# A change to a kernel

A Trainium2 kernel in raw Bass. Each change is traced through the code before it is run; then its result is given, and at the end why.

## The inputs

From the reference program:

~~~python
kernel_name = 'mk_gps_d1_gnn_r8_096f5d'
~~~

The reference program's inputs, by name, type and shape:

~~~text
x: float32 [1250, 512]
src: int32 [40000]
dst: int32 [40000]
L0_gnn_gate_W: float32 [512, 4]
L0_gnn_gate_b: float32 [4]
L0_gnn_Wl: float32 [4, 2, 512, 512]
L0_gnn_bl: float32 [4, 2, 512]
L0_gnn_Wr: float32 [4, 2, 512, 512]
L0_mix_ln1_g: float32 [2, 512]
L0_mix_ln1_b: float32 [2, 512]
L0_mix_ln2_g: float32 [2, 512]
L0_mix_ln2_b: float32 [2, 512]
L0_mix_Wq: float32 [2, 512, 512]
L0_mix_bq: float32 [2, 512]
L0_mix_Wk: float32 [2, 512, 512]
L0_mix_bk: float32 [2, 512]
L0_mix_Wv: float32 [2, 512, 512]
L0_mix_bv: float32 [2, 512]
L0_mix_Wo: float32 [2, 512, 512]
L0_mix_bo: float32 [2, 512]
L0_mix_proj: float32 [2, 256, 64]
L0_mix_W1: float32 [2, 512, 2048]
L0_mix_b1: float32 [2, 2048]
L0_mix_W2: float32 [2, 2048, 512]
L0_mix_b2: float32 [2, 512]
~~~

## The kernel

This version passes the check below. Parts that the changes do not touch are left out, as marked.

~~~python
from contextlib import ExitStack
import numpy as np
import concourse.bass as bass
from concourse import mybir
F32 = mybir.dt.float32
F32R = mybir.dt.float32r
F16 = mybir.dt.float16
BF16 = mybir.dt.bfloat16
I32 = mybir.dt.int32
ACT = mybir.ActivationFunctionType
ALU = mybir.AluOpType
X = mybir.AxisListType.X
MAX_REDUCE = bass.bass_isa.ReduceOp.max
N, D, E = 1250, 512, 40000
T = 10
P = N // T
# ... lines 17 to 30 left out
SPAN = 2 * P
PIECES = N // SPAN
assert BANKS * DG == SPAN
R = 2 * B
# ... lines 35 to 37 left out
DEPTH, HEADS, DH, M = 2, 8, 64, 256
PAIRS = HEADS // 2
VW = DH + 1
# ... lines 41 to 43 left out
NORM = float(DH) ** -0.25
# ... lines 45 to 51 left out
def tile(t):
    return slice(t * P, (t + 1) * P)
def emit_norm_stats(nc, vec, act_done, std_ready, seen, src, st, mv, rstd, std):
    for t in range(T):
        last = nc.vector.bn_stats(st[:, t, :], src[:, t, :])
    vec.drain()
    for t in range(T):
        last = nc.vector.bn_aggr(mv[:, t, :], st[:, t, :])
# ... lines 60 to 63 left out
def stage_normalise_and_index(nc, m, x, src, dst, xn_dram):
    with ExitStack() as ctx:
        def sb(name, shape, dt=F32):
            return ctx.enter_context(nc.sbuf_tensor(name, shape, dt))
# ... lines 68 to 111 left out
        with nc.Block() as block:
# ... lines 113 to 136 left out
            def _(act):
# ... lines 138 to 140 left out
                for t in range(T):
                    act.wait_ge(xn_turned, t + 1)
                    nc.scalar.activation(m.xnT[:, :, tile(t)],
                                         m.ps[:, t % 4, 0:D // 128 * P].rearrange("p (k n) -> p k n", k=K),
                                         ACT.Copy).then_inc(xnT_copied, 1)
            @block.vector
            def _(vec):
# ... lines 148 to 160 left out
                nc.vector.tensor_reduce(chunk_min[:], edge_f[:, 1], X, ALU.min)
                nc.vector.tensor_reduce(chunk_max[:], edge_f[:, 1], X, ALU.max)
# ... lines 163 to 168 left out
                nc.vector.tensor_reduce(step_of[:], step_f[:], X, ALU.add)
# ... lines 170 to 181 left out
                for n in range(2):
                    nc.vector.tensor_reduce(ends[:, n, :], cand[:, n].rearrange("p q g -> p g q"), X, ALU.max)\
                        .then_inc(ends_local, 1) if n else \
                        nc.vector.tensor_reduce(ends[:, n, :], cand[:, n].rearrange("p q g -> p g q"), X, ALU.max)
# ... lines 186 to 235 left out
def stage_count_edges(nc, m):
    LO, STEPS = (1 << LO_BITS) - 1, (1 << STEPS_BITS) - 1
    with ExitStack() as ctx:
        def sb(name, shape, dt):
            return ctx.enter_context(nc.sbuf_tensor(name, shape, dt))
# ... lines 241 to 259 left out
        with nc.Block() as block:
# ... lines 261 to 311 left out
            def _(act):
# ... lines 313 to 321 left out
                with act.Fori(0, NG // BANKS) as turn:
                    for bank in range(BANKS):
# ... lines 324 to 326 left out
                        nc.scalar.activation(m.adjT[:, bass.ds(turn, 1), :, bank * DG:(bank + 1) * DG].rearrange("p o s d -> p (o s) d"),
                                             m.ps[0:P, bank, 0:GW].rearrange("p (d s) -> p s d", s=T),
                                             ACT.Copy).then_inc(banks_free, 1)
def stage_gates_and_first_sum(nc, m, gate_W, gate_b, adj_dram, Wl, Wr):
    with ExitStack() as ctx:
        def sb(name, shape, dt=F32):
            return ctx.enter_context(nc.sbuf_tensor(name, shape, dt))
# ... lines 334 to 365 left out
        with nc.Block() as block:
            @block.sync
            def _(sp):
                sp.dma_start(gw[:], gate_W.rearrange("(k p) e -> p k e", p=128)).then_inc(gate_loaded, 16)
                sp.dma_start(gb[:], gate_b.partition_broadcast(P)).then_inc(gate_loaded, 16)
                for n in range(PIECES):
# ... lines 372 to 374 left out
                sp.wait_ge(adj_stored, 16 * PIECES)
# ... lines 376 to 403 left out
            def _(act):
                for k in range(K):
                    nc.scalar.activation(m.parts[:, XN, 0, k, :], m.xnT[:, k, :], ACT.Copy).then_inc(xn_high, 1)
                act.wait_ge(gate_shifted, 1)
                nc.scalar.activation(lg[:], lg[:], ACT.Exp).then_inc(gate_exp, 1)
                for n, (f, (c0, cn)) in enumerate(SUMS):
                    act.wait_ge(mean_ready, n + 1)
                    nc.scalar.activation(m.parts[:, MEAN, 0, f, c0:c0 + cn], mean[:, n % 2, 0:cn], ACT.Copy).then_inc(mean_high, 1)
# ... lines 412 to 421 left out
            def _(vec):
                nc.vector.tensor_reduce(deg_part[:].rearrange("p (q d) -> p q d", d=SPAN), m.adjT[:].rearrange("p q s d -> p q d s"), X, ALU.add)\
# ... lines 424 to 429 left out
                nc.vector.tensor_reduce(top[:], lg[:], X, ALU.max)
# ... lines 431 to 446 left out
                for i, (d0, dn) in enumerate(CHUNKS):
                    nc.vector.tensor_reduce(top_chunk[:, i:i + 1], m.ps[0:1, i, 0:dn], X, ALU.max)
                vec.drain()
                nc.vector.tensor_reduce(top_all[:], top_chunk[:], X, ALU.max)
                vec.drain()
                nc.vector.tensor_copy(m.top_degree[:], top_all[:])
                def gates_and_ranks():
                    vec.wait_ge(gate_exp, 1)
                    nc.vector.tensor_reduce(total[:], lg[:], X, ALU.add)
# ... lines 456 to 485 left out
def stage_experts(nc, m, x, Wl, bl, Wr, xn_dram, adj_dram, g_dram, u_dram, gnn_dram):
# ... lines 487 to 491 left out
    with ExitStack() as ctx:
        def sb(name, shape, dt=F32):
            return ctx.enter_context(nc.sbuf_tensor(name, shape, dt))
# ... lines 495 to 517 left out
        adj = place("adj", [P, PIECES, T, SPAN], F32R, m.at_parts)
# ... lines 519 to 540 left out
        adj_loaded, x_loaded = [sem(f"adj_loaded{n}") for n in range(PIECES)], [sem(f"x_loaded{n}") for n in range(PIECES)]
# ... lines 542 to 546 left out
        with nc.Block() as block:
            @block.sync
            def _(sp):
# ... lines 550 to 560 left out
                def load_counts(n):
                    sp.dma_start(adj[:, n].bitcast(F32), adj_dram[n]).then_inc(adj_loaded[n], 16)
                def load_g(e, t):
                    n = e * T + t
                    if n >= G_RING:
                        sp.wait_ge(g_low, n - G_RING + 1)
                    sp.dma_start(g_in[:, n % G_RING], g_dram[e, t]).then_inc(g_loaded[n % G_RING], 16)
                def load_u(e, t):
                    n = e * T + t
                    if n >= U_RING:
                        sp.wait_ge(out_added, n - U_RING + 1)
                    sp.dma_start(u_in[:, n % U_RING], u_dram[e, t]).then_inc(u_loaded[n % U_RING], 16)
                for e in range(EXPERTS):
                    sp.dma_start(bl1_rows[e * K:(e + 1) * K, :], bl[e, 0].rearrange("(k p) -> k p", p=128)).then_inc(bl1_loaded, 16)
                load_block(2)
                load_block(3)
                for e in range(EXPERTS):
                    if e:
                        sp.wait_ge(bl2_used, e)
                    sp.dma_start(bl2[:], bl[e, 1].partition_broadcast(P)).then_inc(bl2_loaded, 16)
                    if e < LAST:
                        load_block(4 * e + 4)
                        load_block(4 * e + 5)
                    store(e, 0)
                    if e == LAST:
                        sp.wait_ge(h_summed, EXPERTS * HN)
                        for n in range(2):
                            sp.wait_ge(g_stored[n], 16 * (T // 2) + 16)
                        for t in range(G_RING):
                            load_g(0, t)
                    store(e, 1)
                    if e < LAST:
                        load_block(4 * e + 6)
                        load_block(4 * e + 7)
                    else:
                        load_counts(0)
                        for t in range(G_RING, T):
                            load_g(0, t)
                    store(e, 2)
                for n in range(2):
                    sp.wait_ge(g_stored[n], 16 * (EXPERTS * T // 2) + 16)
                    sp.wait_ge(u_stored[n], 16 * (EXPERTS * T // 2) + 16)
                for e in range(EXPERTS):
                    if e == LAST:
                        sp.wait_ge(out_summed, LAST * T)
                        sp.dma_start(m.mix_landing[:], m.first_mixer_block.rearrange("(k p) n -> p k n", p=128)).then_inc(m.mix_landed, 16)
                    if e == 1:
                        at = 0
                        for c in m.mixer_cols:
                            n = DEPTH * c.shape[1] // 128
                            sp.dma_start(m.col_rows[at:at + n, :], c.rearrange("l (k p) -> (l k) p", p=128)).then_inc(m.cols_loaded, 16)
                            at += n
                        sp.dma_start(m.xm[:], xn_dram.rearrange("(t p) d -> p t d", p=P)).then_inc(m.xm_loaded, 16)
                    for t in range(T):
                        load_u(e, t)
                        if e == 0 and t % 2 == 0:
                            n = t // 2
                            sp.dma_start(acc[:, t:t + 2, :], x[t * P:(t + 2) * P, :].rearrange("(t p) d -> p t d", p=P)).then_inc(x_loaded[n], 16)
                            if n + 1 < PIECES:
                                load_counts(n + 1)
                        if e < LAST:
                            load_g(e + 1, t)
                sp.wait_ge(out_added, EXPERTS * T)
                sp.dma_start(gnn_dram.rearrange("(t p) d -> p t d", p=P), acc[:]).then_inc(m.gnn_stored, 16)
            @block.tensor
            def _(pe):
                def first_layer(e, c):
                    c0, cn = CHUNKS[c]
                    for f in range(K):
                        n = c * K + f
                        if n >= 4:
                            pe.wait_ge(h_exact, e * HN + (n - 3))
                        for source, wt in ((MEAN, 0), (XN, 1)):
                            for k in range(K):
                                last = emit_split_product(nc, m.ps[:, n % 4, 0:cn],
                                                          [w1[:, wt, h, k, f * 128:(f + 1) * 128] for h in range(2)],
                                                          [m.parts[:, source, h, k, c0:c0 + cn] for h in range(2)],
                                                          wt == 0 and k == 0, wt == 1 and k == K - 1)
                        last.then_inc(h_summed, 1)
                def second_layer(e, c):
                    pe.wait_ge(h_low, e * HN + ((c + 1) * K + 2))
                    for t in TILES[c]:
                        at = (t - TILES[c][0]) * P
                        for wt, free, summed in ((0, g_staged, g_summed), (1, u_staged, u_summed)):
                            pe.wait_ge(free, e * T + (t + 1))
                            for k in range(K):
                                last = emit_split_product(nc, m.ps[0:P, 4 + t % 2 * 2 + wt, :],
                                                          [hT[:, c % 2, h, k, at:at + P] for h in range(2)],
# ... lines 649 to 685 left out
            def _(act):
                def weight_high(block_n, e):
# ... lines 688 to 690 left out
                    nc.scalar.activation(dst[:, n, 0], landing[:, n], ACT.Copy).then_inc(w_high, 1)
# ... lines 692 to 700 left out
                def stage_g(e, c):
                    for t in TILES[c]:
                        act.wait_ge(g_summed, e * T + (t + 1))
                        act.wait_ge(g_stored[t % 2], e * (16 * T // 2) + 16 * (t // 2 + 1))
                        nc.scalar.activation(staged[:, t % 2, 0], m.ps[0:P, 4 + t % 2 * 2, :], ACT.Copy).then_inc(g_staged, 1)
                def split_g(e, t):
                    n = e * T + t
                    act.wait_ge(g_loaded[n % G_RING], 16 * (n // G_RING + 1))
                    nc.scalar.activation(g[e % 2][:, 0, t, :], g_in[:, n % G_RING], ACT.Copy).then_inc(g_high, 1)
# ... lines 710 to 804 left out
                        vec.drain()
                        if e == 0:
                            vec.wait_ge(x_loaded[t // 2], 16)
                        nc.vector.tensor_tensor(acc[:, t, :], acc[:, t, :], o[:, t % 2, :], ALU.add).then_inc(out_added, 1)
                        if e == LAST - 1:
                            if t == 0:
                                vec.wait_ge(m.xm_loaded, 16)
                            nc.vector.bn_stats(m.mixer_stats[:, t, :], m.xm[:, t, :])
def stage_mixer(nc, m, w, gnn_dram):
    WQ, WK, WV, WO = range(4)
    QUARTERS = FF // D
    BLOCKS = 4 + 2 * QUARTERS
    W1 = [4 + 2 * b for b in range(QUARTERS)]
    W2 = [5 + 2 * b for b in range(QUARTERS)]
    SLOT = [0, 1, 0, 1] + [0, 1, 2, 3] * (QUARTERS // 2)
    OUT_TILES = 512 // (2 * VW)
    CW = 6 * K + FT
    xm = m.xm
    with ExitStack() as ctx:
        def sb(name, shape, dt=F32):
            return ctx.enter_context(nc.sbuf_tensor(name, shape, dt))
        def sem(name):
            return ctx.enter_context(nc.semaphore(name))
        qp = sb("qp", [P, 2, 2 * M])
        qpT = sb("qpT", [128, 2, 4 * P])
        tmp = qpT
        context = sb("context", [128, 2, 4, VW])
        proj = sb("proj", [128, 2, 2, DH])
        projT = sb("projT", [128, 2 * M])
        halves = sb("halves", [128, 2])
        col_rows = m.col_rows
        all_cols = sb("all_cols", [128, DEPTH * CW])
        layer_cols = sb("layer_cols", [128, CW])
        cols = layer_cols[:, 0:4 * K].rearrange("p (a k) -> p a k", a=4)
        qk_bias = layer_cols[:, 4 * K:6 * K].rearrange("p (a k) -> p a k", a=2)
        b1 = layer_cols[:, 6 * K:CW]
        rows = sb("rows", [P, 3, D])
        st = m.mixer_stats
        mv = sb("mv1", [P, T, 2])
        std = sb("std1", [P, T])
        rstd = sb("rstd1", [P, T])
        k_max = sb("k_max", [P, 2, T])
        k_top = sb("k_top", [P, 2])
        k_all = sb("k_all", [P, 2])
        diag = sb("diag", [P, 2, PAIRS, T, 2])
        k_shift = sb("k_shift", [P, T, 2])
        q_max = sb("q_max", [P, 2, 2])
        q_shift = sb("q_shift", [P, 2, 2])
        rden = sb("rden", [P, 2, OUT_TILES, 2])
        eps_feature = sb("eps_feature", [128, 1])
        SLOT_BYTES, KP_BYTES = 2 * K * D * 4, T * D * 4
        at_y = -(-nc.sbuf_base // 64) * 64
        at_qk = at_y + 2 * K * N * 4
        at_v = m.at_mix
        at_o = at_v + V_BYTES
        at_kp = at_o + KP_BYTES
        assert at_qk + 2 * K * N * 4 <= m.at_xm and at_kp + 2 * KP_BYTES <= nc.sbuf_top
# ... lines 862 to 866 left out
        qT = place("qT", [128, K, N], F32, at_qk)
        kT = place("kT", [128, K, N], F32, at_qk + K * N * 4)
        hT = place("hidT", [128, 2, K, N], F32R, at_qk)
        kp = place("kp", [P, 2, T, D], F32, at_kp)
# ... lines 871 to 877 left out
        rows_loaded, proj_loaded = sem("rows_loaded"), sem("proj_loaded")
        w_landed, w_high, w_split = m.mix_landed, sem("w_high"), sem("w_split")
        cols_turned, layer_cols_ready = sem("cols_turned"), sem("layer_cols_ready")
        proj_turned, projT_ready, halves_ready = sem("proj_turned"), sem("projT_ready"), sem("halves_ready")
        var_ready, std_made, z_ready, y_turned = sem("var_ready1"), sem("std_made1"), sem("z_ready"), sem("y_turned")
        exact_ready, high_ready, low_ready = sem("exact_ready"), sem("high_ready"), sem("low_ready")
        qk_summed, qk_copied, v_summed, v_ready = sem("qk_summed"), sem("qk_copied"), sem("v_summed"), sem("v_ready")
        squares_ready, diag_summed, eps_ready = sem("squares_ready"), sem("diag_summed"), sem("eps_ready")
        diag_copied = sem("diag_copied")
        ks_summed, ks_copied, k_top_ready, k_all_ready = sem("ks_summed"), sem("ks_copied"), sem("k_top_ready"), sem("k_all_ready")
        k_shift_ready, k_exp, kp_ready = sem("k_shift_ready"), sem("k_exp"), sem("kp_ready")
        context_summed, context_ready = sem("context_summed"), sem("context_ready")
        qs_summed, q_shift_ready, q_exp = sem("qs_summed"), sem("q_shift_ready"), sem("q_exp")
        qp_turned, qpT_ready, o_summed, o_ready = sem("qp_turned"), sem("qpT_ready"), sem("o_summed"), sem("o_ready")
        bo_added, b2_added, o_turned, oT_high, oT_low = sem("bo_added"), sem("b2_added"), sem("o_turned"), sem("oT_high"), sem("oT_low")
        wo_summed, wo_added, h_summed, ff_summed, ff_added = (
            sem("wo_summed"), sem("wo_added"), sem("ffh_summed"), sem("ff_summed"), sem("ff_added"))
        TURNS = [(k, g) for g in GROUPS3 for k in range(K)]
        G = len(TURNS)
        NQ = K * len(CHUNKS)
        NT = PAIRS * T
        HQ = K * len(CHUNKS)
        SPLITS = 2 * G + QUARTERS * HQ
        def turn_split(half, n):
            return half * G + n + (K if half and n >= 2 * K else 0)
        def hidden_split(n):
            return 2 * G + n if n >= K else G + 2 * K + n
        FT_ALL = QUARTERS * T
        ATTENTION = range(-2, PAIRS)
        def keys_of(b):
            return b + 2 if b + 2 < PAIRS else None
        def features_of(b):
            return b + 1 if 0 <= b + 1 < PAIRS else None
        FEATURES_AT = [(), ()] + [(s,) for s in range(3)] + [(3, 4), (5,), (6, 7), (8,), (9,)] + [(), ()]
        assert sorted(t for tiles in FEATURES_AT for t in tiles) == list(range(T)) and len(FEATURES_AT) == T + 2
        OUT_GROUPS = [(t, min(t + OUT_TILES, T)) for t in range(0, T, OUT_TILES)]
        NOG = PAIRS * len(OUT_GROUPS)
        with nc.Block() as block:
            @block.sync
            def _(sp):
                for i in range(DEPTH):
                    blocks = [w[a][i] for a in ("Wq", "Wk", "Wv", "Wo")]
                    for b in range(QUARTERS):
                        blocks += [w["W1"][i, :, b * D:(b + 1) * D], w["W2"][i, b * D:(b + 1) * D, :]]
                    for n, a in enumerate(blocks):
                        if i * BLOCKS + n:
                            sp.wait_ge(w_split, i * BLOCKS + n)
                        if n == WO:
                            sp.wait_ge(context_summed, i * PAIRS + PAIRS)
                        if i or n:
                            sp.dma_start(landing[:], a.rearrange("(k p) n -> p k n", p=128)).then_inc(w_landed, 16)
                        if n == WQ:
                            pv = w["proj"][i].rearrange("(a p) d -> p a d", p=128)
                            if i:
                                sp.wait_ge(proj_turned, i)
                            for c in range(2):
# ... lines 934 to 941 left out
            @block.tensor
            def _(pe):
                def parts(n):
                    return slots[SLOT[n]]
                def turn_rows(i, half, g):
                    t0, t1 = GROUPS3[g]
                    pe.wait_ge(z_ready, i * 2 * T + (half * T + t1))
                    for k in range(K):
                        n = g * K + k
                        if n >= 4:
                            pe.wait_ge(exact_ready, i * SPLITS + (turn_split(half, n - 4) + 1))
                        for t in range(t0, t1):
                            last = nc.tensor.transpose(m.ps[:, n % 4, (t - t0) * P:(t - t0 + 1) * P], z[:, t, k * 128:(k + 1) * 128],
                                                       m.ident[0:P, 0:P])
                        last.then_inc(y_turned, 1)
                def y_columns(i, half, c):
                    pe.wait_ge(low_ready, i * SPLITS + (turn_split(half, (c + 1) * K - 1) + 1))
                def diagonals(i, a):
                    pe.wait_ge(squares_ready, i * 2 * PAIRS + (a + 1) * PAIRS)
                    for j in range(PAIRS):
                        for t in range(T):
                            at = ((a * PAIRS + j) * T + t) * 2
                            last = nc.tensor.matmul(m.ps[0:P, 2, at:at + 2], squares[j][:, tile(t)], halves[:], start=True, stop=True)
                    last.then_inc(diag_summed, 1)
                def query_scores(i, b, s):
                    if b * T + s >= 2:
                        pe.wait_ge(q_exp, i * NT + (b * T + s - 1))
                    nc.tensor.matmul(m.ps[0:P, 6 + s % 2, :], qT[:, b, tile(s)], projT[:], start=True, stop=True).then_inc(qs_summed, 1)
                def attention_block(i, b):
                    jk, jf = keys_of(b), features_of(b)
                    for s in range(T + 2):
                        if b >= 0 and 2 <= s < T:
                            query_scores(i, b, s)
                        if jk is not None and s < T:
                            if jk * T + s >= 2:
                                pe.wait_ge(ks_copied, i * NT + (jk * T + s - 1))
                            if jf and s == 1:
                                pe.wait_ge(context_ready, i * PAIRS + jf)
                            nc.tensor.matmul(m.ps[0:P, 2 + s % 2, :], kT[:, jk, tile(s)], projT[:], start=True, stop=True).then_inc(ks_summed, 1)
                        t = s - 1
                        if b >= 0 and 0 <= t < T:
                            pe.wait_ge(q_exp, i * NT + (b * T + t + 1))
                            if b * T + t >= 2:
                                pe.wait_ge(qpT_ready, i * NT + (b * T + t - 1))
                            for c in range(4):
                                last = nc.tensor.transpose(m.ps[:, t % 2, c * P:(c + 1) * P], qp[:, t % 2, c * 128:(c + 1) * 128],
                                                           m.ident[0:P, 0:P])
                            last.then_inc(qp_turned, 1)
                        t = s - 2
                        if b >= 0 and 0 <= t < T:
                            group = b * len(OUT_GROUPS) + t // OUT_TILES
                            if t == 0:
                                pe.wait_ge(context_ready, i * PAIRS + (b + 1))
                            if t % OUT_TILES == 0 and group >= 2:
                                pe.wait_ge(o_ready, i * NOG + (group - 1))
                            pe.wait_ge(qpT_ready, i * NT + (b * T + t + 1))
                            for h in range(2):
                                at = (t % OUT_TILES * 2 + h) * VW
                                for a in range(2):
                                    last = nc.tensor.matmul(m.ps[0:P, 4 + group % 2, at:at + VW],
                                                            qpT[:, t % 2, (2 * h + a) * P:(2 * h + a + 1) * P], context[:, b % 2, 2 * h + a, :],
                                                            start=(a == 0), stop=(a == 1))
                            last.then_inc(o_summed, 1)
                    if b + 1 in ATTENTION and b + 1 >= 0:
                        query_scores(i, b + 1, 0)
                        query_scores(i, b + 1, 1)
                    if jf is not None:
                        pe.wait_ge(kp_ready, i * NT + (jf * T + T))
                        if jk is not None:
                            pe.wait_ge(ks_copied, i * NT + (jk * T + T))
                        elif jf:
                            pe.wait_ge(context_ready, i * PAIRS + jf)
                        for c in range(4):
                            for t in range(T):
                                last = nc.tensor.matmul(m.ps[:, 3, c * VW:(c + 1) * VW], kp[:, jf % 2, t, c * 128:(c + 1) * 128],
                                                        v[:, t, 2 * jf + c // 2, :], start=(t == 0), stop=(t == T - 1))
                        last.then_inc(context_summed, 1)
                pe.wait_ge(m.cols_loaded, 16 * len(m.mixer_cols))
                nc.tensor.transpose(m.ps[:, 6, 0:DEPTH * CW], col_rows[:], m.ident[0:DEPTH * CW, 0:DEPTH * CW]).then_inc(cols_turned, 1)
                with pe.Fori(0, DEPTH) as i:
                    turn_rows(i, 0, 0)
                    pe.wait_ge(proj_loaded, i * 32 + 32)
                    for a in range(2):
                        last = nc.tensor.transpose(m.ps[:, 4, a * 128:(a + 1) * 128], proj[:, a].rearrange("p c d -> p (c d)"), m.ident[:])
                    last.then_inc(proj_turned, 1)
                    turn_rows(i, 0, 1)
                    pe.wait_ge(projT_ready, i + 1)
                    pe.wait_ge(layer_cols_ready, i + 1)
                    n = 0
                    for block_n in (WQ, WK):
                        pe.wait_ge(w_split, i * BLOCKS + (block_n + 1))
                        wt = parts(block_n)
                        for c, (c0, cn) in enumerate(CHUNKS):
                            if block_n == WQ:
                                y_columns(i, 0, c)
                            for f in range(K):
                                if n >= 4:
                                    pe.wait_ge(qk_copied, i * 2 * NQ + (n - 3))
                                for k in range(K):
                                    last = emit_split_product(nc, m.ps[:, 4 + n % 4, 0:cn],
                                                              [wt[:, h, k, f * 128:(f + 1) * 128] for h in range(2)],
                                                              [yT[:, h, k, c0:c0 + cn] for h in range(2)], k == 0, k == K - 1)
                                last.then_inc(qk_summed, 1)
                                n += 1
                            if block_n == WQ and c == 0:
# ... lines 1047 to 1064 left out
                    for b in ATTENTION:
# ... lines 1066 to 1117 left out
            def _(act):
                def weight_high(i, n):
                    act.wait_ge(w_landed, i * 16 * BLOCKS + 16 * (n + 1))
                    nc.scalar.activation(slots[SLOT[n]][:, 0], landing[:], ACT.Copy).then_inc(w_high, 1)
# ... lines 1122 to 1148 left out
                with act.Fori(0, DEPTH) as i:
                    def project(a, c):
                        dstT, (c0, cn) = (qT, kT)[a], CHUNKS[c]
# ... lines 1152 to 1156 left out
                            if c == len(CHUNKS) - 1:
                                act.drain()
                                if a == 1 and f == 0:
                                    act.wait_ge(diag_summed, i * 2 + 1)
                                nc.scalar.activation(squares[f][:], dstT[:, f, :], ACT.Square).then_inc(squares_ready, 1)
                    def hidden(b, c):
                        c0, cn = CHUNKS[c]
                        for f in range(K):
                            n = b * HQ + c * K + f
                            act.wait_ge(h_summed, i * QUARTERS * HQ + (n + 1))
                            act.wait_ge(low_ready, i * SPLITS + (hidden_split(n) - 1))
                            nc.scalar.activation(tmp[:, n % 2, 0:cn], m.ps[:, 4 + n % 4, 0:cn], ACT.Gelu, bias=b1[:, b * K + f:b * K + f + 1])\
                                .then_inc(exact_ready, 1)
                    norm_rows(i, 0, lambda: project(0, 0))
                    project(0, 1)
                    weight_high(i, WK)
                    project(0, 2)
                    weight_high(i, WV)
                    for c in range(len(CHUNKS)):
                        project(1, c)
                    for b in ATTENTION:
                        jk, jf = keys_of(b), features_of(b)
                        for s in range(T + 2):
                            if b >= 0 and s < T:
                                act.wait_ge(q_shift_ready, i * NT + (b * T + s + 1))
                                if b * T + s >= 2:
                                    act.wait_ge(qp_turned, i * NT + (b * T + s - 1))
                                for h in range(2):
                                    last = nc.scalar.activation(qp[:, s % 2, h * M:(h + 1) * M], m.ps[0:P, 6 + s % 2, h * M:(h + 1) * M], ACT.Exp,
                                                                bias=q_shift[:, s % 2, h:h + 1])
                                last.then_inc(q_exp, 1)
                            t = s - 1
                            if b >= 0 and 0 <= t < T:
                                act.wait_ge(qp_turned, i * NT + (b * T + t + 1))
                                if b * T + t >= 2:
                                    act.wait_ge(o_summed, i * NT + (b * T + t - 1))
                                nc.scalar.activation(qpT[:, t % 2, :], m.ps[:, t % 2, 0:4 * P], ACT.Identity, bias=eps_feature[:])\
                                    .then_inc(qpT_ready, 1)
                            if jk is not None and s < T:
                                act.wait_ge(ks_summed, i * NT + (jk * T + s + 1))
                                nc.scalar.activation(kp[:, jk % 2, s, :], m.ps[0:P, 2 + s % 2, :], ACT.Copy).then_inc(ks_copied, 1)
                            for t in FEATURES_AT[s] if jf is not None else ():
                                if t == 0:
                                    act.wait_ge(k_shift_ready, i * PAIRS + (jf + 1))
                                for h in range(2):
                                    scores = kp[:, jf % 2, t, h * M:(h + 1) * M]
                                    last = nc.scalar.activation(scores, scores, ACT.Exp, bias=k_shift[:, t, h:h + 1])
                                last.then_inc(k_exp, 1)
                            if b == PAIRS - 1 and s == 4:
                                weight_high(i, WO)
                            if b == PAIRS - 1 and s == 9:
                                weight_high(i, W1[0])
                        if jf is not None:
                            act.wait_ge(context_summed, i * PAIRS + (jf + 1))
                            nc.scalar.activation(context[:, jf % 2], m.ps[:, 3, 0:4 * VW].rearrange("p (c n) -> p c n", c=4), ACT.Copy)\
                                .then_inc(context_ready, 1)
                    for n, (k, (t0, t1)) in enumerate(TURNS):
                        act.wait_ge(o_turned, i * G + (n + 1))
                        nc.scalar.activation(yT[:, 0, k, t0 * P:t1 * P], m.ps[:, n % 4, 0:(t1 - t0) * P], ACT.Copy).then_inc(oT_high, 1)
                    norm_rows(i, 1, lambda: hidden(0, 0))
                    for b in range(QUARTERS):
                        for c in range(len(CHUNKS)):
                            if (b, c) != (0, 0):
                                hidden(b, c)
                            if c == 0:
                                if b >= 2:
                                    act.wait_ge(ff_summed, i * FT_ALL + (b - 1) * T)
                                weight_high(i, W2[b])
                            if c == 2 and b + 1 < QUARTERS:
                                weight_high(i, W1[b + 1])
                    act.wait_ge(ff_summed, i * FT_ALL + FT_ALL)
            @block.vector
            def _(vec):
                nc.vector.memset(projT[:], 0.0)
                nc.vector.memset(halves[:], 0.0)
                nc.vector.memset(eps_feature[:], FEATURE_EPS).then_inc(eps_ready, 1)
                vec.drain()
                for h in range(2):
                    last = nc.vector.memset(halves[h * DH:(h + 1) * DH, h:h + 1], 0.5)
                last.then_inc(halves_ready, 1)
                vec.wait_ge(cols_turned, 1)
                nc.vector.tensor_copy(all_cols[:], m.ps[:, 6, 0:DEPTH * CW])
                vec.wait_ge(m.xm_loaded, 16)
                def norm_group(i, half, g):
                    t0, t1 = GROUPS3[g]
                    if half:
                        for t in range(t0, t1):
                            nc.vector.bn_stats(st[:, t, :], xm[:, t, :])
                        vec.drain()
                    for t in range(t0, t1):
                        last = nc.vector.bn_aggr(mv[:, t, :], st[:, t, :])
                    last.then_inc(var_ready, 1)
                    vec.wait_ge(std_made, i * 6 + (half * 3 + g + 1))
                    nc.vector.reciprocal(rstd[:, t0:t1], std[:, t0:t1])
                    vec.drain()
                    for t in range(t0, t1):
                        nc.vector.tensor_scalar(z[:, t, :], xm[:, t, :], mv[:, t, 0:1], rstd[:, t:t + 1],
                                                ALU.subtract, ALU.mult).then_inc(z_ready, 1)
                def split_high(i, n, dst, width):
                    vec.wait_ge(exact_ready, i * SPLITS + (n + 1))
                    nc.vector.tensor_copy(dst, tmp[:, n % 2, 0:width]).then_inc(high_ready, 1)
                def split_group(i, half, g):
                    t0, t1 = GROUPS3[g]
                    for k in range(K):
                        split_high(i, turn_split(half, g * K + k), yT[:, 0, k, t0 * P:t1 * P], (t1 - t0) * P)
                with vec.Fori(0, DEPTH) as i:
                    norm_group(i, 0, 0)
                    norm_group(i, 0, 1)
                    nc.vector.tensor_copy(layer_cols[:, 0:6 * K].rearrange("p (a k) -> p a k", a=6),
                                          all_cols[:, 0:6 * DEPTH * K].rearrange("p (a l k) -> p l a k", a=6, l=DEPTH)[:, bass.ds(i, 1)]
                                          .rearrange("p o a k -> p (o a) k"))
                    nc.vector.tensor_copy(b1, all_cols[:, 6 * DEPTH * K:].rearrange("p (l f) -> p l f", l=DEPTH)[:, bass.ds(i, 1)]
                                          .rearrange("p o f -> p (o f)"))
                    vec.drain()
                    nc.vector.tensor_scalar(qk_bias, qk_bias, NORM, None, ALU.mult).then_inc(layer_cols_ready, 1)
                    vec.wait_ge(proj_turned, i + 1)
                    for h in range(2):
                        last = nc.vector.tensor_copy(projT[h * DH:(h + 1) * DH, h * M:(h + 1) * M], m.ps[h * DH:(h + 1) * DH, 4, 0:M])
                    last.then_inc(projT_ready, 1)
                    split_group(i, 0, 0)
                    norm_group(i, 0, 2)
                    split_group(i, 0, 1)
                    split_group(i, 0, 2)
                    vec.wait_ge(rows_loaded, i * 48 + 48)
                    for t in range(T):
                        vec.wait_ge(v_summed, i * T + (t + 1))
                        if t == 0:
                            nc.vector.memset(v[:, :, :, DH:VW], 1.0)
                        nc.vector.tensor_tensor(v[:, t, :, 0:DH], m.ps[0:P, t % 2, :].rearrange("p (h c) -> p h c", h=HEADS),
                                                rows[:, 0, :].rearrange("p (h c) -> p h c", h=HEADS), ALU.add).then_inc(v_ready, 1)
                    vec.wait_ge(diag_summed, i * 2 + 2)
                    nc.vector.tensor_copy(diag[:].rearrange("p a j t h -> p (a j t h)"), m.ps[0:P, 2, 0:2 * PAIRS * T * 2]).then_inc(diag_copied, 1)
                    vec.drain()
                    for b in ATTENTION:
                        jk, jf = keys_of(b), features_of(b)
                        for s in range(T + 2):
                            if b >= 0 and s < T:
                                vec.wait_ge(qs_summed, i * NT + (b * T + s + 1))
                                nc.vector.tensor_reduce(q_max[:, s % 2, :], m.ps[0:P, 6 + s % 2, :].rearrange("p (h c) -> p h c", h=2), X, ALU.max)
                                vec.drain()
                                if b * T + s >= 2:
                                    vec.wait_ge(q_exp, i * NT + (b * T + s - 1))
                                nc.vector.scalar_tensor_tensor(q_shift[:, s % 2, :], q_max[:, s % 2, :], -1.0, diag[:, 0, b, s, :],
                                                               ALU.mult, ALU.subtract).then_inc(q_shift_ready, 1)
                            if s == 1 and jf is not None:
                                vec.wait_ge(k_all_ready, i * PAIRS + (jf + 1))
                                for h in range(2):
                                    last = nc.vector.tensor_scalar(k_shift[:, :, h], diag[:, 1, jf, :, h], k_all[:, h:h + 1], -1.0,
                                                                   ALU.add, ALU.mult)
                                last.then_inc(k_shift_ready, 1)
                            t = s - 1
                            if jk is not None and 0 <= t < T:
                                vec.wait_ge(ks_copied, i * NT + (jk * T + t + 1))
                                nc.vector.tensor_reduce(k_max[:, :, t], kp[:, jk % 2, t, :].rearrange("p (h c) -> p h c", h=2), X, ALU.max)
                            t = s - 2
                            if b >= 0 and 0 <= t < T and (t % OUT_TILES == OUT_TILES - 1 or t == T - 1):
                                group, t0 = b * len(OUT_GROUPS) + t // OUT_TILES, t // OUT_TILES * OUT_TILES
                                n = t + 1 - t0
                                vec.wait_ge(o_summed, i * NT + (b * T + t + 1))
                                ov = m.ps[0:P, 4 + group % 2, 0:n * 2 * VW].rearrange("p (t h c) -> p t h c", h=2, c=VW)
                                nc.vector.reciprocal(rden[:, group % 2, 0:n, :], ov[:, :, :, DH])
                                vec.drain()
                                nc.vector.tensor_tensor(o[:, t0:t + 1, 2 * b * DH:(2 * b + 2) * DH].rearrange("p t (h c) -> p t h c", h=2),
                                                        ov[:, :, :, 0:DH],
                                                        rden[:, group % 2, 0:n, :].unsqueeze(3).to_broadcast([P, n, 2, DH]),
                                                        ALU.mult).then_inc(o_ready, 1)
                        if jk is not None:
                            vec.drain()
                            nc.vector.tensor_reduce(k_top[:], k_max[:], X, ALU.max).then_inc(k_top_ready, 1)
# ... lines 1326 to 1363 left out
            def _(pool):
# ... lines 1365 to 1371 left out
                for i in range(DEPTH):
# ... lines 1373 to 1381 left out
                    for b in ATTENTION:
                        jk, jf = keys_of(b), features_of(b)
                        if jf is not None:
                            for t in range(T):
                                pool.wait_ge(k_exp, i * NT + jf * T + t + 1)
                                pool.tensor_scalar(kp[:, jf % 2, t, :], kp[:, jf % 2, t, :], FEATURE_EPS, 1.0, ALU.add, ALU.mult).then_inc(kp_ready, 1)
                        if jk is not None:
                            pool.wait_ge(k_top_ready, i * PAIRS + jk + 1)
# ... lines 1390 to 1408 left out
def stage_shift_unit(nc, m, out):
    MARK, SHL, SHR, LO, DIGITS, OUT = 0, 39, 40, 64, 16, 128
    WIDE = OUT + 2 * DIGITS
    with ExitStack() as ctx:
        def sb(name, shape, dt=F32):
            return ctx.enter_context(nc.sbuf_tensor(name, shape, dt))
# ... lines 1415 to 1445 left out
        with nc.Block() as block:
# ... lines 1447 to 1467 left out
            def _(vec):
# ... lines 1469 to 1488 left out
                v.tensor_reduce(best[:], first[:], X, ALU.max)
# ... lines 1490 to 1534 left out
def gps_block(nc, a, out):
    xn_dram = nc.dram_tensor("xn_dram", [N, D], F32, kind="Internal").ap()
    adj_dram = nc.dram_tensor("adj_dram", [PIECES, P, T, SPAN], F32, kind="Internal").ap()
# ... lines 1538 to 1540 left out
    with ExitStack() as ctx:
        ctx.enter_context(nc.allow_non_contiguous_dma(reason="bias vectors, one feature per partition"))
        def sb(name, shape, dt=F32):
            return ctx.enter_context(nc.sbuf_tensor(name, shape, dt))
        m = OnChip()
        m.ps = ctx.enter_context(nc.psum_tensor("ps", [128, 8, 512], F32))
# ... lines 1547 to 1564 left out
        with ExitStack() as graph:
# ... lines 1566 to 1569 left out
            with ExitStack() as counting:
                def csb(name, shape, dt=F32):
                    return counting.enter_context(nc.sbuf_tensor(name, shape, dt))
                m.adjT = csb("adjT", [P, PIECES, T, SPAN])
# ... lines 1574 to 1603 left out
~~~

## The check

Each version is built for the chip and then run in the instruction-level simulator with its race detector on. The run must end, and the outputs must be finite and agree with the reference within bounds. A version can fail by a data race, a semaphore race, a deadlock, NaN or inf, wrong values, a read of memory that it has not written, or a refusal by the build. The simulator fills memory that was never written with NaN and refuses most reads of bytes that still belong to an earlier tile.

## Change 1, to the kernel above

~~~diff
--- before.py
+++ after.py
@@ -830,7 +830,7 @@
         tmp = qpT
         context = sb("context", [128, 2, 4, VW])
         proj = sb("proj", [128, 2, 2, DH])
-        projT = sb("projT", [128, 2 * M])
+        projT = sb("projT", [128, M])
         halves = sb("halves", [128, 2])
         col_rows = m.col_rows
         all_cols = sb("all_cols", [128, DEPTH * CW])
@@ -903,6 +903,8 @@
         def hidden_split(n):
             return 2 * G + n if n >= K else G + 2 * K + n
         FT_ALL = QUARTERS * T
+        def half_bank(s):
+            return slice(s % 2 * M, (s % 2 + 1) * M)
         ATTENTION = range(-2, PAIRS)
         def keys_of(b):
             return b + 2 if b + 2 < PAIRS else None
@@ -966,7 +968,10 @@
                 def query_scores(i, b, s):
                     if b * T + s >= 2:
                         pe.wait_ge(q_exp, i * NT + (b * T + s - 1))
-                    nc.tensor.matmul(m.ps[0:P, 6 + s % 2, :], qT[:, b, tile(s)], projT[:], start=True, stop=True).then_inc(qs_summed, 1)
+                    for h in range(2):
+                        rows_of = slice(h * DH, (h + 1) * DH)
+                        last = nc.tensor.matmul(m.ps[0:P, 6 + h, half_bank(s)], qT[rows_of, b, tile(s)], projT[rows_of, :], start=True, stop=True)
+                    last.then_inc(qs_summed, 1)
                 def attention_block(i, b):
                     jk, jf = keys_of(b), features_of(b)
                     for s in range(T + 2):
@@ -975,9 +980,13 @@
                         if jk is not None and s < T:
                             if jk * T + s >= 2:
                                 pe.wait_ge(ks_copied, i * NT + (jk * T + s - 1))
-                            if jf and s == 1:
+                            if jf and s == 0:
                                 pe.wait_ge(context_ready, i * PAIRS + jf)
-                            nc.tensor.matmul(m.ps[0:P, 2 + s % 2, :], kT[:, jk, tile(s)], projT[:], start=True, stop=True).then_inc(ks_summed, 1)
+                            for h in range(2):
+                                rows_of = slice(h * DH, (h + 1) * DH)
+                                last = nc.tensor.matmul(m.ps[0:P, 2 + h, half_bank(s)], kT[rows_of, jk, tile(s)], projT[rows_of, :],
+                                                        start=True, stop=True)
+                            last.then_inc(ks_summed, 1)
                         t = s - 1
                         if b >= 0 and 0 <= t < T:
                             pe.wait_ge(q_exp, i * NT + (b * T + t + 1))
@@ -1004,7 +1013,6 @@
                             last.then_inc(o_summed, 1)
                     if b + 1 in ATTENTION and b + 1 >= 0:
                         query_scores(i, b + 1, 0)
-                        query_scores(i, b + 1, 1)
                     if jf is not None:
                         pe.wait_ge(kp_ready, i * NT + (jf * T + T))
                         if jk is not None:
@@ -1016,6 +1024,8 @@
                                 last = nc.tensor.matmul(m.ps[:, 3, c * VW:(c + 1) * VW], kp[:, jf % 2, t, c * 128:(c + 1) * 128],
                                                         v[:, t, 2 * jf + c // 2, :], start=(t == 0), stop=(t == T - 1))
                         last.then_inc(context_summed, 1)
+                    if b + 1 in ATTENTION and b + 1 >= 0:
+                        query_scores(i, b + 1, 1)
                 pe.wait_ge(m.cols_loaded, 16 * len(m.mixer_cols))
                 nc.tensor.transpose(m.ps[:, 6, 0:DEPTH * CW], col_rows[:], m.ident[0:DEPTH * CW, 0:DEPTH * CW]).then_inc(cols_turned, 1)
                 with pe.Fori(0, DEPTH) as i:
@@ -1182,7 +1192,7 @@
                                 if b * T + s >= 2:
                                     act.wait_ge(qp_turned, i * NT + (b * T + s - 1))
                                 for h in range(2):
-                                    last = nc.scalar.activation(qp[:, s % 2, h * M:(h + 1) * M], m.ps[0:P, 6 + s % 2, h * M:(h + 1) * M], ACT.Exp,
+                                    last = nc.scalar.activation(qp[:, s % 2, h * M:(h + 1) * M], m.ps[0:P, 6 + h, half_bank(s)], ACT.Exp,
                                                                 bias=q_shift[:, s % 2, h:h + 1])
                                 last.then_inc(q_exp, 1)
                             t = s - 1
@@ -1194,7 +1204,8 @@
                                     .then_inc(qpT_ready, 1)
                             if jk is not None and s < T:
                                 act.wait_ge(ks_summed, i * NT + (jk * T + s + 1))
-                                nc.scalar.activation(kp[:, jk % 2, s, :], m.ps[0:P, 2 + s % 2, :], ACT.Copy).then_inc(ks_copied, 1)
+                                nc.scalar.activation(kp[:, jk % 2, s, :].rearrange("p (h c) -> p h c", h=2), m.ps[0:P, 2:4, half_bank(s)],
+                                                     ACT.Copy).then_inc(ks_copied, 1)
                             for t in FEATURES_AT[s] if jf is not None else ():
                                 if t == 0:
                                     act.wait_ge(k_shift_ready, i * PAIRS + (jf + 1))
@@ -1227,7 +1238,6 @@
                     act.wait_ge(ff_summed, i * FT_ALL + FT_ALL)
             @block.vector
             def _(vec):
-                nc.vector.memset(projT[:], 0.0)
                 nc.vector.memset(halves[:], 0.0)
                 nc.vector.memset(eps_feature[:], FEATURE_EPS).then_inc(eps_ready, 1)
                 vec.drain()
@@ -1270,9 +1280,7 @@
                     vec.drain()
                     nc.vector.tensor_scalar(qk_bias, qk_bias, NORM, None, ALU.mult).then_inc(layer_cols_ready, 1)
                     vec.wait_ge(proj_turned, i + 1)
-                    for h in range(2):
-                        last = nc.vector.tensor_copy(projT[h * DH:(h + 1) * DH, h * M:(h + 1) * M], m.ps[h * DH:(h + 1) * DH, 4, 0:M])
-                    last.then_inc(projT_ready, 1)
+                    nc.vector.tensor_copy(projT[:], m.ps[:, 4, 0:M]).then_inc(projT_ready, 1)
                     split_group(i, 0, 0)
                     norm_group(i, 0, 2)
                     split_group(i, 0, 1)
@@ -1292,7 +1300,7 @@
                         for s in range(T + 2):
                             if b >= 0 and s < T:
                                 vec.wait_ge(qs_summed, i * NT + (b * T + s + 1))
-                                nc.vector.tensor_reduce(q_max[:, s % 2, :], m.ps[0:P, 6 + s % 2, :].rearrange("p (h c) -> p h c", h=2), X, ALU.max)
+                                nc.vector.tensor_reduce(q_max[:, s % 2, :], m.ps[0:P, 6:8, half_bank(s)], X, ALU.max)
                                 vec.drain()
                                 if b * T + s >= 2:
                                     vec.wait_ge(q_exp, i * NT + (b * T + s - 1))
~~~

### Trace

1. The hunks in order.
 - `projT` shrinks from `[128, 2 * M]` to `[128, M]`, M = 256.
 - `half_bank(s)` gives fp32 columns 0:256 for even s and 256:512 for odd s.
 - `query_scores` becomes two matmuls over 64 rows each, into banks 6 and 7, in the half of s.
 - Key scores become two such matmuls into banks 2 and 3. The `context_ready` wait moves from s == 1 to s == 0.
 - `query_scores(i, b + 1, 1)` moves behind the context matmuls of bank 3.
 - ScalarE's Exp reads `6 + h, half_bank(s)`, and its key copy reads `2:4, half_bank(s)`.
 - VectorE loses the memset of `projT`. Its two copies become one, and `q_max` is reduced from `6:8, half_bank(s)`.

2. Who writes `projT`, and are the values right? The PE transposes `proj[:, a]`, flattened as `(c d)`, into bank 4 columns a * 128. Partitions are therefore c * 64 + d and columns cover the 256 features. The old copies took rows 0:64 into columns 0:256 and rows 64:128 into columns 256:512, with zeros elsewhere. The new copy keeps both row halves under the same 256 columns. A product over rows h * 64 to h * 64 + 63 equals the old column half h, since the other rows met zeros. All 128 partitions and 256 columns are written before `projT_ready`, so removing the memset leaves no unwritten byte. `halves` and `eps_feature` keep their own memsets and the drain.

3. Are the operands legal? Both matmul inputs start at partition 0 or 64, with 64 rows on each side. The output is 125 partitions by 256 fp32, 1024 bytes inside one 2048-byte bank. The copy out has shape `[P, 2, 256]` on both sides. The reduction turns `[P, 2, 256]` into `[P, 2]`. ScalarE and VectorE may read PSUM, and each takes one PSUM tensor here. The two matmuls use different row tiles, and the Trainium skill's PSUM page forbids different row tiles in one bank at once. Row tile 0 always goes to bank 6 or 2 and row tile 1 always to bank 7 or 3, so adjacent score matmuls respect that. One increment on the second suffices because matmuls complete in program order.

4. Do `start=True` matmuls damage the other half? Each is also `stop=True`. A start clears the bank's written bits but not its data, so half 0 stays readable after a start in half 1. No accumulation is open in banks 6 or 7. The context group in bank 3 comes after `ks_copied` reaches jk * T + T, or after key scores have ended altogether. The moved query matmul writes only 6 and 7. No sum is lost.

5. Does the moved wait close the reuse of bank 3? At b = 0, jk = 2 and jf = 1. Key score s = 0 now writes bank 3 columns 0:256, where context 0 occupied columns 0:260. `context_ready >= 1` precedes it and follows the ScalarE copy. At b = 1 the count is 2. At b = -1, jf = 0 and no context has been made in this layer. Closed for that reader.

6. Can the moved wait or matmul deadlock? The copy that raises `context_ready` to jf stands at the end of ScalarE's previous block, and needs only context matmuls already issued. Before `query_scores(b + 1, 1)` the PE waits for all `kp_ready` of jf. Those come from Exp steps inside ScalarE's block b. ScalarE meets score 1 of b + 1 only in its next block. For b = -1, score 0 is issued, then context 0, then score 1; nothing in context 0 needs score 1. No cycle results.

7. Do key scores keep the PE apart from ScalarE within a bank? Before, `2 + s % 2` gave bank 2 to even steps and 3 to odd ones. Now every step uses both banks.
 - b = -2, jk = 0, s = 0: the PE writes banks 2 and 3, columns 0:256, and `ks_summed` becomes 1.
 - s = 1: `jk * T + s >= 2` is false, so no wait precedes the writes to columns 256:512 of banks 2 and 3. ScalarE, released by `ks_summed >= 1`, reads `m.ps[0:P, 2:4, 0:256]`. Nothing orders that copy with the s = 1 matmuls.
 - s = 5, middle: the PE waits `ks_copied >= 4`, which means scores 0 to 3 have been copied. Score 4 may be under copy while the PE writes score 5.
 - s = 9: the wait is `ks_copied >= 8`; score 8 has the same freedom.
 The bytes are disjoint, but bank and partitions 0:125 are the same. The Trainium skill's PSUM page says TensorE writing and ScalarE or VectorE reading one bank × quadrant at once raises `PSUM_COLLISION`, disjoint columns included.

8. Does another PE wait sit in between? At b = -2 neither the query nor the transpose branch runs, so s = 0 and s = 1 stand directly one after the other. The wait for `t = s - 1` on `q_exp` exists only for b >= 0 and comes after the key matmuls. The overlap stays open.

9. The query side, b = 0, s = 2: the wait is `q_exp >= 1`, so score 0 is finished and score 1 is not. The PE writes banks 6 and 7 columns 0:256. VectorE may be reducing, or ScalarE exponentiating, columns 256:512 of the same banks. At s = 9 the wait is `q_exp >= 8`, leaving score 8 unordered with the write of score 9.

10. The two readers also meet. VectorE may reduce score s + 1 once `qs_summed` allows it, while ScalarE still runs Exp on score s. `vec.wait_ge(q_exp, ...)` comes after the reduction and protects only `q_shift`. Formerly these were banks 6 and 7; now both readers touch both banks. The skill counts read against read as a collision too.

11. Arithmetic, shapes, unwritten memory and wait cycles close. The column halves separate bytes only, while the waits still allow one step of overlap, which formerly fell in another bank. The first meeting is layer 0, b = -2: PE writing score 1 into banks 2 and 3 while ScalarE copies score 0 out of them. The key matmuls are back to back, so the overlap is very likely. The expectation is a PSUM bank conflict; the remaining doubt is whether the detector compares banks or bytes.

Verdict before the run: it fails with a data race (chance of passing: 24 in 100).

### Result

The version failed with a data race.

~~~text
PsumBankConflict: PSUM bank conflict (core 0): Activation READ(ps) and the earlier PE WRITE(ps) both use PSUM bank 2, partitions 0-31, and nothing orders them: the earlier instruction is PE instruction #4158 and engine Activation is only synchronized with PE instructions through #4157.
Prior Instruction I-6122 :  PE Matmult out=[dt.float32@ps_set+1280:[[4096, 125], [1, 256]]] in=[dt.float32@projT_set:[[256, 64], [1, 256]], dt.float32@kT_5190_set+125:[[5000, 64], [1, 125]]] start_tensor_calc=True stop_tensor_calc=True tile_size=(64, 128) tile_position=(0, 0) 
Current Instruction I-10231 : ACT Activation wait:S[ks_summed]>=R[Activation_tmp_10228] out=[dt.float32@kp_5192_set:[[10240, 125], [1, 512]]] in=[dt.float32@ps_set+1024:[[4096, 125], [512, 2], [1, 256]], 0, 1, 0] func=ActivationFunctionType.Copy  update:S[ks_copied]++1
~~~

## Trying a fix

Step 7 found it: PE matmul #4158, in row tile (0, 0), writes bank 2 at byte 1280 for s = 1 while ScalarE copies s = 0 from byte 1024. Steps 9 and 10 give the query twin. Each score must wait until its predecessor is consumed, keeping row tiles in separate banks.

~~~diff
--- before.py
+++ after.py
@@ -967,6 +967,6 @@
                     last.then_inc(diag_summed, 1)
                 def query_scores(i, b, s):
-                    if b * T + s >= 2:
-                        pe.wait_ge(q_exp, i * NT + (b * T + s - 1))
+                    if b * T + s >= 1:
+                        pe.wait_ge(q_exp, i * NT + (b * T + s))
                     for h in range(2):
                         rows_of = slice(h * DH, (h + 1) * DH)
@@ -979,6 +979,6 @@
                             query_scores(i, b, s)
                         if jk is not None and s < T:
-                            if jk * T + s >= 2:
-                                pe.wait_ge(ks_copied, i * NT + (jk * T + s - 1))
+                            if jk * T + s >= 1:
+                                pe.wait_ge(ks_copied, i * NT + (jk * T + s))
                             if jf and s == 0:
                                 pe.wait_ge(context_ready, i * PAIRS + jf)
~~~

Both waits now cover the previous score, so the PE enters banks 2, 3, 6 or 7 only after ScalarE has left them; VectorE then reduces score s + 1 only after Exp s. The risk is a cycle. Exp s - 1 and copy s - 1 need PE work only through step s - 1, and score 1 of a block needs Exp 0, for which score 0 and the context are already issued. A hidden conflict in left-out lines remains the main doubt. Chance of passing: 88 in 100.

The patched version passed the check.

The run confirms that the two raised waits end the fault with both 64-row products kept; it does not prove the `q_exp` hunk alone, nor the patched version on a chip, where it was not run. "byte 1280" and "byte 1024" are false: both offsets count fp32 elements. The patch cures the fault and gives up the PE's one score of lead over ScalarE, which shared banks forbid.

## Why change 1 failed

The rule is on the Trainium skill's PSUM page: two engines may not use one bank × quadrant unordered, even at disjoint columns. Before the change, `2 + s % 2` and `6 + s % 2` put neighbouring scores in different banks, so a wait that left one score open was enough.

A chip can be harmed too, where the two accesses overlap in time: the page measured status 1004 for such pairs, with mostly wrong data for colliding readers. This kernel on a chip: not run.

The trace in hindsight. The forecast was right, and step 7 decided it; its recounts hold, as does step 8 on the missing wait. The doubt in step 11 is settled: the detector compares banks and partitions, since the reported column ranges are disjoint. Steps 9 and 10 named query-side overlaps in banks 6 and 7. They follow from the printed waits but were not run alone. In the patched version `q_exp` >= b * T + s closes both, since the PE writes a score only after Exp of the one before. Steps 4 and 6 also touch code that is partly left out, such as the rest of the PE's loop and the source of `k_all_ready`.

To carry over. When a double buffer that alternated PSUM banks is changed to alternate column halves within shared banks, recheck every wait by bank and quadrant. A wait that lets two engines overlap by one step is sound only while that step uses another bank or other quadrants.
